# A change to a kernel

A Trainium2 kernel in raw Bass. Each change is traced through the code before it is run; then its result is given, and at the end why.

## The inputs

The reference program's inputs, by name, type and shape:

~~~text
x: float32 [12500, 128]
src: int32 [412500]
dst: int32 [412500]
edge_attr_64: float32 [412500, 64]
edge_weight: float32 [412500]
L0_gnn_W_msg_w: float32 [128, 192]
L0_gnn_W_msg_b: float32 [128]
L0_gnn_W_msg2_w: float32 [128, 128]
L0_gnn_W_msg2_b: float32 [128]
L0_gnn_W_apply_w: float32 [128, 256]
L0_gnn_W_apply_b: float32 [128]
L1_gnn_W_self: float32 [128, 128]
L1_gnn_b_self: float32 [128]
L1_gnn_W_nb: float32 [128, 128]
L1_gnn_b_nb: float32 [128]
L1_gnn_gamma: float32 [128]
L1_gnn_beta: float32 [128]
~~~

## The kernel

This version passes the check below. Parts that the changes do not touch are left out, as marked.

~~~python
import concourse.bass as bass
from concourse import mybir
from contextlib import ExitStack
F32 = mybir.dt.float32
BF16 = mybir.dt.bfloat16
I32 = mybir.dt.int32
ALU = mybir.AluOpType
ACT = mybir.ActivationFunctionType
AX = mybir.AxisListType
ds = bass.ds
P = 128
N = 12500
E = 412500
DE = 64
G = 4
T = -(-E // (P * G)) * G
EP = T * P
NG = T // G
NBODY = NG // 8
NPOOL = -(-NG // 8)
NPAIR = -(-NPOOL // 2)
NTF, NREST = divmod(N, P)
NBATCH = -(-(N + P) // (P * G))
NT = NBATCH * G
NP = NT * P
LEN = EP // P
PARTS = 8
FINAL = [min(T, (E - N + (c + 1) * G * P - 1) // P + 1) for c in range(NBATCH)]
X1_AT = -(-FINAL[0] // G) + 3
LAST_BODIES = X1_AT // 8
BIG = 3.4028234e38
LN_EPS = 1e-5
NORM_EPS = 1e-9
FILLS = -(-T // 512)
WS = ["wn", "wa1", "w2", "wa2", "wself", "wnb"]
BS = ["b_msg", "b2", "b_apply", "b_self", "b_nb", "gamma", "beta"]
def gnn(nc, x, edge_t, src_ring, dst_halo, dst_tiles, tile_base, weight_flat, mats, we, rows, out):
    p_table = nc.dram_tensor("p_table", (NP, P), F32, kind="Internal").ap()
    h_table = nc.dram_tensor("h_table", (NP, P), F32, kind="Internal").ap()
    ht_rows = nc.dram_tensor("ht_rows", (NBATCH * P, G * P), F32, kind="Internal").ap()
    self_rows = nc.dram_tensor("self_rows", (NP, P), F32, kind="Internal").ap()
    coef_flat = [nc.dram_tensor(n, (EP,), F32, kind="Internal").ap() for n in ("inv_flat", "alpha_flat")]
    with ExitStack() as ctx:
        def sb(name, shape, dt=F32):
            return ctx.enter_context(nc.sbuf_tensor(name, shape, dt))
        def sem(name):
            return ctx.enter_context(nc.semaphore(name))
        acc = sb("acc", [P, NP])
        xq = sb("xq", [P, NT, P])
        work = sb("work", [P, (10 * G + T // P + 1) * P])
        dloc = sb("dloc", [P, T])
        coef = sb("coef", [P, T])
        base = sb("base", [1, T], I32)
        rows_ring = sb("rows_ring", [P, 8 * G, P])
        idx = sb("idx", [P, 2, 16 * G], I32)
        onehot = sb("onehot", [P, 2, G * P])
        wmat = sb("wmat", [P, len(WS), P])
        we_sb = sb("we_sb", [2 * DE, P])
        brow = sb("brow", [P, len(BS), P])
        ident = sb("ident", [P, P])
        iota = sb("iota", [P, P])
        ones_b = sb("ones_b", [P, P], BF16)
        bias3 = sb("bias3", [P, 4, P], BF16)
        onec = sb("onec", [P, 1])
        zeroc = sb("zeroc", [P, 1])
        eps = sb("eps", [P, 1])
        unit_eps = sb("unit_eps", [P, 1])
        stat6 = sb("stat6", [P, NT, 6])
        mean = sb("mean", [P, NT])
        var = sb("var", [P, NT])
        sc_a = sb("sc_a", [P, NT])
# ... lines 72 to 77 left out
        def bias_rows(n):
            return bias3[:, bias_at[n]:bias_at[n] + 1, :].to_broadcast([P, G, P])
        def over4(n):
            return brow[:, BS.index(n):BS.index(n) + 1, :].to_broadcast([P, G, P])
        def four(ap):
            return ap.rearrange("p (t f) -> p t f", f=P)
        def flat(ap):
            return ap.rearrange("p t f -> p (t f)")
        def tiles(ap):
            return [ap[:, t * P:(t + 1) * P] for t in range(G)]
        def batch(c):
            return ds(c * (G * P), G * P)
        def q_rows(c):
            return xq[:, ds(c * G, G), :]
        def q_tile(c, t):
            return flat(xq[:, ds(c * G + t, 1), :])
        def u_tile(c, t):
            return acc[:, ds(c * (G * P) + t * P, P)]
        def of_tile(arr, c, t):
            return arr[:, ds(c * G + t, 1)]
        def scan_arrays(room):
            halo = room[:, 0:LEN + 2].bitcast(I32)
            eq = room[:, 3 * LEN + 2:3 * LEN + 2 + (LEN + 2) // 2].bitcast(BF16)[:, 0:LEN + 1]
            return halo, room[:, 0:LEN], room[:, LEN + 2:2 * LEN + 2], room[:, 2 * LEN + 2:3 * LEN + 2], eq
# ... lines 102 to 115 left out
        banks = [ctx.enter_context(nc.psum_tensor(f"bank{i}", [P, G * P], F32)) for i in range(8)]
# ... lines 117 to 121 left out
        names = """weights_loaded counts_in_loaded soft_in_loaded tile_arrays_loaded pad_zeroed constants_made
# ... lines 123 to 126 left out
            scalars_staged scalars_turned coef_filled sums_zeroed0 dloc_ready x_reloaded
            counts_made m1t_in_psum m1t_ready m2_in_psum m2_ready onehot0_ready sums0_in_psum sums0_added
            ht_loaded pre_in_psum pre_added x1_in_psum x1_added var1_ready root1_ready scale1_ready h2_ready sums_zeroed1
            h2_turned h2t_ready self_in_psum self_ready
# ... lines 131 to 133 left out
        S = {n: sem(n) for n in names}
# ... lines 135 to 137 left out
        s_x = [sem(f"x_loaded_{n}") for n in range(-(-NBATCH // 3))]
        s_rows = [[sem(f"rows{layer}_gathered_{k}") for k in range(8)] for layer in range(2)]
        s_idx = [S2["idx0_loaded"], S2["idx1_loaded"]]
        block = ctx.enter_context(nc.Block())
        def later(c, lag=1):
            return not isinstance(c, int) or c >= lag
        def each(eng, count, body):
            body(0)
            with eng.Fori(1, count) as c:
                body(c)
        def rounds(eng, body, slots, lag=0):
            for c in range(slots):
                body(c, c, 0)
            with eng.Fori(1, NBATCH // slots) as i:
                for h in range(slots):
                    body(slots * i + h, h, i)
            for c in range(NBATCH // slots * slots, NBATCH + lag):
                body(c, c % slots, c // slots)
        def pairs(eng, body, lag=0):
            rounds(eng, body, 2, lag)
        def used(slots, h):
            return (NBATCH - 1 - h) // slots + 1
        def has(c, lag=0):
            return not isinstance(c, int) or 0 <= c - lag < NBATCH
        def before(c, h, i):
            return c - 1, 1 - h, (i if h else i - 1)
        def bodies(eng, body, between=(), beside=None):
            between = dict(between)
            body(0)
            at = 1
            for stop in [*sorted(between), PRE]:
                for i in range(at, stop):
                    body(i)
                at = stop
                if stop in between:
                    between[stop]()
            beside = beside or body
            for i in range(PRE, PRE + NBATCH):
                beside(i)
            for i in range(PRE + NBATCH, NPOOL + 1):
                body(i)
        def closing(i, k, step):
            if isinstance(i, int) and i >= LAST_BODIES:
                step(8 * i + k - X1_AT)
        def live(i, k, lag):
            return not isinstance(i, int) or 0 <= 8 * i + k - lag < NG
        class Order:
            def __init__(self, eng, s):
                self.eng, self.s, self.start, self.n = eng, s, 0, 0
            def mark(self, ins):
                self.n += 1
                ins.then_inc(self.s, 1)
                return self.start + self.n
            def after(self, value):
                self.eng.wait_ge(self.s, value)
            def link(self, ins):
                self.n += 1
                ins.then_inc(self.s, 1)
                self.eng.wait_ge(self.s, self.start + self.n)
            def rounds(self, body, slots):
                start = self.start + self.n
                def counted(c, h, i):
                    self.start, self.n = start + c, 0
                    body(c, h, i)
                    assert self.n == 1
                rounds(self.eng, counted, slots)
                self.start, self.n = start + NBATCH, 0
        CHUNKS1 = [*(range(c, c + 2) for c in range(0, 20, 2)), *(range(c, c + 1) for c in range(20, NBATCH))]
        def columns(arr, chunk):
            return arr[:, chunk[0] * G:(chunk[-1] + 1) * G]
        STRIDE = 4
        at_step = [1 + STRIDE * (n + 1) for n in range(11)]
        PRE = at_step[-1] + 6
        PARTS0 = [range(c, min(c + 3, NBATCH)) for c in range(0, NBATCH, 3)]
        @block.sync
        def _(sp):
            def tiled(table, t0, t1):
                return table[t0 * P:t1 * P, :].rearrange("(t p) f -> p t f", p=P)
            def table_rows(table, c):
                return table[ds(c * (G * P), G * P), :].rearrange("(t p) f -> p t f", p=P)
            def load_x(n):
                t0, t1 = PARTS0[n][0] * G, min((PARTS0[n][-1] + 1) * G, NTF)
                sp.dma_start(xq[:, t0:t1, :], tiled(x, t0, t1)).then_inc(s_x[n], 16)
            load_x(0)
            sp.dma_start(brow[:, :, :].rearrange("p k f -> p (k f)"), rows.partition_broadcast(P)).then_inc(S["rows_loaded"], 16)
# ... lines 223 to 234 left out
            def store_p(c, h, i):
                if has(c):
                    sp.wait_ge(S["ht0_ready"], c + 1)
                    sp.dma_start(ht_rows[ds(c * P, P), :], ht0[h]).then_inc(S2["ht_stored"][h], 16)
                if has(c, 1):
                    c, h, i = before(c, h, i)
                    sp.wait_ge(S["p_ready"], c + 1)
                    sp.dma_start(table_rows(p_table, c), four(p_out[h])).then_inc(S2["p_stored"][h], 16)
            pairs(sp, store_p, lag=1)
            def store_scalars(n):
                sp.wait_ge(S["scalars_ready"], 2 * PARTS) if n else sp.wait_ge(S["counts_made"], 1)
                tot = (cnt_arrays, soft_arrays)[n][3]
                sp.dma_start(coef_flat[n].rearrange("(p l) -> p l", p=P), tot).then_inc(S["scalars_stored"], 16)
            def stage_scalars(n):
                whole = T // P
                sp.wait_ge(S["scalars_stored"], 16 * n + 16)
                sp.dma_start(stage[:, 0:whole, :], coef_flat[n][0:whole * P * P].rearrange("(b t e) -> t b e", t=P, e=P)).then_inc(S["scalars_staged"], 16)
                sp.dma_start(stage[0:T - whole * P, whole, :], coef_flat[n][whole * P * P:EP].rearrange("(t e) -> t e", e=P)).then_inc(S["scalars_staged"], 16)
            def load_idx(layer, pair):
                h = (pair + layer) % 2
                sp.dma_start(idx[:, h, :], src_ring[pair, :, :]).then_inc(s_idx[layer][h], 16)
            def loads0(i):
                edges0(i, i - PRE if isinstance(i, int) and 0 <= i - PRE < NBATCH else None)
            def load_pre(c):
                if later(c):
                    sp.wait_ge(S["pre_added"], c)
                sp.dma_start(ht_in, ht_rows[ds(c * P, P), :]).then_inc(S["ht_loaded"], 16)
                if not isinstance(c, int) or c < NBATCH - 1:
                    sp.dma_start(xq[:, ds(c * G, G), :], table_rows(x, c)).then_inc(S["x_reloaded"], 16)
                else:
                    sp.dma_start(xq[:, NTF - 1, :], x[(NTF - 1) * P:NTF * P, :]).then_inc(S["x_reloaded"], 16)
                    sp.dma_start(xq[0:NREST, NTF, :], x[NTF * P:N, :]).then_inc(S["x_reloaded"], 16)
            def edges0(i, beside=None):
                for chunk in range(4 * i, min(4 * i + 4, -(-NG // 2))):
                    if chunk >= 4:
                        sp.wait_ge(S["m1t_in_psum"], 2 * chunk - 6)
                    sp.dma_start(ef_ring[chunk % 4], edge_t[chunk, :, :]).then_inc(S2["edges_loaded"][chunk % 4], 16)
                if i >= 2 and i % 2 == 0 and i // 2 + 1 < NPAIR:
                    sp.wait_ge(S["m1t_in_psum"], 8 * i)
                    load_idx(0, i // 2 + 1)
                if beside is not None:
                    load_pre(beside)
            def load_soft():
                sp.wait_ge(S["coef_filled"], FILLS)
                sp.dma_start(soft_arrays[0], dst_halo).then_inc(S["soft_in_loaded"], 16)
                sp.dma_start(wgt, weight_flat.rearrange("(p l) -> p l", p=P)).then_inc(S["soft_in_loaded"], 16)
# ... lines 281 to 286 left out
            def reuse_x():
                sp.wait_ge(S["pad_zeroed"], 2)
                stage_scalars(1)
                loads0(PRE)
            for stop, what in ((2, load_soft), (at_step[-1] + 1, lambda: store_scalars(1)), (PRE, reuse_x)):
                for i in range(at, stop):
                    loads0(i)
# ... lines 294 to 303 left out
            def next_idx(i):
                if i >= 2 and i % 2 == 0 and i // 2 + 1 < NPAIR:
                    sp.wait_ge(S["sums1_in_psum"], 8 * i)
                    load_idx(1, i // 2 + 1)
            def beside1(c, h, i):
                if has(c):
                    if later(c, 2):
                        sp.wait_ge(S["h2_turned"], c - 1)
                    sp.dma_start(four(h2_in[h]), table_rows(h_table, c)).then_inc(S2["h2_loaded"][h], 16)
                if has(c, 2):
                    sp.wait_ge(S["self_ready"], c - 1)
                    sp.dma_start(table_rows(self_rows, c - 2), four(self_out[h])).then_inc(S2["self_stored"][h], 16)
                next_idx(c)
# ... lines 317 to 321 left out
            def load_self(c):
                if c >= 4:
                    sp.wait_ge(S["u_ready"], c - 3)
                sp.dma_start(four(self_in[c % 4]), table_rows(self_rows, c)).then_inc(S2["self_loaded"][c % 4], 16)
            def store_out(c):
                sp.wait_ge(S["fin_ready"], c + 1)
                done = S2["out_stored"][c % 4]
                if (c + 1) * G > NTF:
                    for t in range(c * G, NTF):
                        sp.dma_start(out[t * P:(t + 1) * P, :], four(fin[c % 4])[:, t - c * G, :]).then_inc(done, 16)
                    sp.dma_start(out[NTF * P:N, :], four(fin[c % 4])[0:NREST, NTF - c * G, :]).then_inc(done, 16)
                else:
                    sp.dma_start(table_rows(out, c), four(fin[c % 4])).then_inc(done, 16)
            for c in range(4):
                load_self(c)
            for i in range(NBATCH + 2, NPOOL):
                next_idx(i)
            ahead = 14
# ... lines 340 to 349 left out
        def _(pool):
# ... lines 351 to 362 left out
            def gather(layer, table, i):
# ... lines 364 to 368 left out
                for h in range(2):
                    for k in range(4):
                        if later(i):
                            pool.wait_ge(used, 8 * i + 4 * h + k - 7)
                        if h + k == 0 or later(i):
                            pool.sem_inc(S["pool_turns"], 1)
                        if not live(i, 4 * h + k, 0):
                            break
                        for j in range(G):
# ... lines 378 to 396 left out
        def _(act):
            act.wait_ge(S["constants_made"], 7)
            def root0(n):
                act.wait_ge(S["var0_ready"], n + 1)
                act.activation(columns(sc_a, PARTS0[n]), columns(var, PARTS0[n]), ACT.Sqrt, bias=eps[:, :], scale=1.0 / P).then_inc(S["root0_ready"], 1)
# ... lines 402 to 413 left out
                        act.wait_ge(S["p_in_psum"], c1 - 1)
                        act.wait_ge(S2["ht_stored"][h1], 16 * (c1 // 2))
                    act.activation(ht0[h1], ps_z[h1][:, :], ACT.Relu).then_inc(S["ht0_ready"], 1)
                if 0 <= c - 2 < NBATCH:
                    c2 = c - 2
                    act.wait_ge(S["p_in_psum"], c2 + 1)
                    if c2 >= 2:
                        act.wait_ge(S2["p_stored"][h], 16 * (c2 // 2))
                    act.activation(p_out[h], ps_m1t[h][:, :], ACT.Copy).then_inc(S["p_ready"], 1)
            root0(0)
            for n, part in enumerate(PARTS0):
                if n + 1 < len(PARTS0):
                    root0(n + 1)
                for c in part:
                    table_p(c)
            table_p(NBATCH)
            table_p(NBATCH + 1)
            def fill(n):
                for q in range(FILLS):
                    act.wait_ge(S["scalars_turned"], n * FILLS + q + 1)
                    width = min(512, T - 512 * q)
                    act.activation(coef[:, 512 * q:512 * q + width], ps_m1t[q % 2][:, 0:width], ACT.Copy).then_inc(S["coef_filled"], 1)
            def clear(a, z):
                act.activation(acc[:, a:z], zeroc[:, :].to_broadcast([P, z - a]), ACT.Copy).then_inc(S["sums_zeroed0"], 1)
            act.wait_ge(S["limits0_made"], 1)
            clear(0, LEN + 2)
            act.wait_ge(S["counts_made"], 1)
            clear(LEN + 2, 2 * LEN + 2)
            clear(3 * LEN + 2, NP)
            act.wait_ge(S["dloc_ready"], 1)
            act.wait_ge(S["scalars_stored"], 16)
            clear(2 * LEN + 2, 3 * LEN + 2)
            fill(0)
            def layer0(i):
                for k in range(8):
                    if live(i, k, 0):
                        g, slot = 8 * i + k, k % 2
                        act.wait_ge(S["m1t_in_psum"], g + 1)
                        if later(g, 2):
                            act.wait_ge(S["m2_in_psum"], g - 1)
                        act.activation(m1t_sb[slot], ps_m1t[slot][:, :], ACT.Relu).then_inc(S["m1t_ready"], 1)
                    if live(i, k, 1):
                        g, slot = 8 * i + k - 1, (k + 1) % 2
                        act.wait_ge(S["m2_in_psum"], g + 1)
                        if later(g, 2):
                            act.wait_ge(S["sums0_in_psum"], g - 1)
                        act.activation(m2_sb[slot], ps_m2[slot][:, :], ACT.Relu).then_inc(S["m2_ready"], 1)
                    closing(i, k, x1_step)
            def x1_step(s):
                for n, chunk in enumerate(CHUNKS1):
                    if chunk[-1] == s - 3:
                        act.wait_ge(S["var1_ready"], n + 1)
                        act.activation(columns(sc_a, chunk), columns(var, chunk), ACT.Sqrt, bias=eps[:, :], scale=1.0 / P).then_inc(S["root1_ready"], 1)
                c = s - 6
                if 0 <= c < NBATCH:
                    h, n = c % 2, [c in chunk for chunk in CHUNKS1].index(True)
                    act.wait_ge(S["scale1_ready"], n + 1)
                    if c >= 2:
                        act.wait_ge(S2["h2_stored"][h], 16 * (c // 2))
                    for t in range(G):
                        at = c * G + t
                        ins = act.activation(four(h2_out[h])[:, t, :], xq[:, at, :], ACT.Relu, bias=mean[:, at:at + 1], scale=sc_a[:, at:at + 1])
                    ins.then_inc(S["h2_ready"], 1)
                    act.wait_ge(S["h2_ready"], c + 1)
                    act.dma_start(h_table[c * G * P:(c + 1) * G * P, :].rearrange("(t p) f -> p t f", p=P), four(h2_out[h])).then_inc(S2["h2_stored"][h], 16)
            def exponentials():
                act.wait_ge(S["less_max_ready"], PARTS)
                act.activation(wgt, wgt, ACT.Exp).then_inc(S["exp_ready"], 1)
            bodies(act, layer0, {at_step[4]: exponentials})
            for s in range(8 * (NPOOL + 1) - X1_AT, NBATCH + 6):
                x1_step(s)
            fill(1)
            def self_part(c, h, i):
                act.wait_ge(S["h2_turned"], c + 1)
                if later(c, 2):
                    act.wait_ge(S["self_in_psum"], c - 1)
                act.activation(h2t[h], ps_m1t[h][:, :], ACT.Copy).then_inc(S["h2t_ready"], 1)
                act.wait_ge(S["self_in_psum"], c + 1)
                if later(c, 2):
                    act.wait_ge(S2["self_stored"][h], 16 * i)
                act.activation(self_out[h], ps_m2[h][:, :], ACT.Copy).then_inc(S["self_ready"], 1)
            for c in range(NBATCH):
                self_part(c, c % 2, c // 2)
            def four_of(arr, c):
                return arr[:, c * G:(c + 1) * G]
            order = Order(act, S["scalar_order"])
            def tail_step(s):
                c = s
                if 0 <= c < NBATCH:
                    act.wait_ge(S["sums1_added"], FINAL[c])
                    if c >= 2:
                        act.wait_ge(S["norms_in_psum"], c - 1)
                    act.activation(squares[c % 2], acc[:, c * G * P:(c + 1) * G * P], ACT.Square).then_inc(S["squares_ready"], 1)
                c = s - 1
                if 0 <= c < NBATCH:
                    act.wait_ge(S["norms_in_psum"], c + 1)
                    act.activation(four_of(sc_a, c), four_of(ps_norm, c), ACT.Sqrt).then_inc(S["norm_root_ready"], 1)
                c = s - 5
                if 0 <= c < NBATCH:
                    act.wait_ge(S["unit_arg_ready"], c + 1)
                    order.link(act.activation(four_of(sc_b, c), four_of(sc_b, c), ACT.Sqrt))
                    act.activation(four_of(sc_b, c), four_of(sc_b, c), ACT.Square, bias=unit_eps[:, :]).then_inc(S["unit_root_ready"], 1)
                c = s - 7
                if 0 <= c < NBATCH:
                    act.wait_ge(S["var2_ready"], c + 1)
                    act.activation(four_of(sc_b, c), four_of(sc_b, c), ACT.Sqrt, scale=1.0 / P).then_inc(S["root2_ready"], 1)
                c = s - 9
                if 0 <= c < NBATCH:
                    act.wait_ge(S["scale2_ready"], c + 1)
                    for at in range(c * G, c * G + G):
                        tile = acc[:, at * P:(at + 1) * P]
                        ins = act.activation(tile, tile, ACT.Identity, bias=mean[:, at:at + 1], scale=sc_b[:, at:at + 1])
                    ins.then_inc(S["rows2_ready"], 1)
            for s in range(NBATCH + 9):
                tail_step(s)
        @block.vector
        def _(dve):
            order = Order(dve, S["vector_order"])
            link = order.link
            def row_stats(src, c):
                dve.sem_inc(S["vector_turns"], 1)
                for t in range(G):
                    ins = dve.bn_stats(flat(stat6[:, ds(c * G + t, 1), :]), src(c, t))
                return ins
            def mean_and_var():
                me, se, mo, so = (stat6[:, :, n] for n in (1, 2, 4, 5))
                link(dve.tensor_tensor(mean[:, :], me, mo, ALU.subtract))
                link(dve.tensor_tensor(mean[:, :], mean[:, :], mean[:, :], ALU.mult))
                link(dve.scalar_tensor_tensor(var[:, :], mean[:, :], P / 4.0, se, ALU.mult, ALU.add))
                link(dve.tensor_tensor(var[:, :], var[:, :], so, ALU.add))
                link(dve.tensor_scalar(var[:, :], var[:, :], 1.0 / P, None, ALU.mult))
                link(dve.tensor_tensor(mean[:, :], me, mo, ALU.add))
                link(dve.tensor_scalar(mean[:, :], mean[:, :], 0.5, None, ALU.mult))
            def normalise(dst, src, c, scale):
                for t in range(G):
                    ins = dve.tensor_scalar(dst(t), src(c, t), of_tile(mean, c, t), of_tile(scale, c, t), ALU.subtract, ALU.mult)
                return ins
# ... lines 551 to 553 left out
            def cuts(n):
                return [(i * LEN // n, (i + 1) * LEN // n) for i in range(n)]
            def scan(dst, mask, data, op0, op1, initial, back, n):
                way = slice(None, None, -1) if back else slice(None)
                for a, z in cuts(n)[way]:
                    link(dve.tensor_tensor_scan(dst[:, a:z][:, way], mask[:, a:z][:, way], data[:, a:z][:, way], initial, op0, op1))
                    initial = dst[:, a:a + 1] if back else dst[:, z - 1:z]
# ... lines 561 to 583 left out
            def equalities(arrays, n):
                halo, _, _, _, eq = arrays
                for a, z in cuts(n):
                    z += z == LEN
                    link(dve.tensor_tensor(eq[:, a:z], halo[:, a + 1:z + 1], halo[:, a:z], ALU.is_equal))
            def forward(arrays, mask, data, op0, op1, initial, n):
                carried_scan(arrays[2], mask, data, op0, op1, initial, False, n)
            def back_over(arrays, n):
                _, _, fwd, tot, eq = arrays
                same_after = eq[:, 1:LEN + 1]
                for a, z in cuts(n):
                    link(dve.scalar_tensor_tensor(fwd[:, a:z], same_after[:, a:z], 0.0, fwd[:, a:z], ALU.is_equal, ALU.mult))
                carried_scan(tot, same_after, fwd, ALU.mult, ALU.add, 0.0, True, n)
            def raw_stats(n, chunk):
                me, se, mo, so = (stat6[:, chunk[0] * G:(chunk[-1] + 1) * G, j] for j in (1, 2, 4, 5))
                mu, v = columns(mean, chunk), columns(var, chunk)
                link(dve.tensor_tensor(mu, me, mo, ALU.subtract))
                link(dve.scalar_tensor_tensor(v, mu, P / 4.0, mu, ALU.mult, ALU.mult))
                link(dve.tensor_tensor(v, v, se, ALU.add))
                return mu, v, me, mo, so
            def shift_and_scale(chunk):
                r, mu = columns(sc_a, chunk), columns(mean, chunk)
                link(dve.reciprocal(r, r))
                return dve.scalar_tensor_tensor(mu, mu, -0.5, r, ALU.mult, ALU.mult)
# ... lines 608 to 619 left out
            def stats0(n):
                dve.wait_ge(s_x[n], 16 if n < len(PARTS0) - 1 else 32)
                for c in PARTS0[n]:
                    for at in range(c * G, c * G + G):
                        ins = dve.bn_stats(stat6[:, at, :], xq[:, at, :])
                link(ins)
                mu, v, me, mo, so = raw_stats(n, PARTS0[n])
                link(dve.tensor_tensor(mu, me, mo, ALU.add))
                dve.tensor_tensor(v, v, so, ALU.add).then_inc(S["var0_ready"], 1)
            def norm0(n):
                dve.wait_ge(S["root0_ready"], n + 1)
                link(shift_and_scale(PARTS0[n]))
                dve.sem_inc(S["scale0_ready"], 1)
                for c in PARTS0[n]:
                    if c >= 2:
                        dve.wait_ge(S["normed0_turned"], c - 1)
                    for t in range(G - 1):
                        at = c * G + t
                        ins = dve.tensor_scalar(normed0[c % 2][:, t, :], xq[:, at, :], sc_a[:, at:at + 1], mean[:, at:at + 1], ALU.mult, ALU.add)
                    ins.then_inc(S["normed0_ready"], 1)
# ... lines 640 to 658 left out
            def limits():
                dve.wait_ge(S["soft_in_loaded"], 32)
                equalities(soft_arrays, PARTS)
                for a, z in cuts(PARTS):
                    link(dve.tensor_scalar(lim[:, a:z], same_before[:, a:z], 2.0, -1.0, ALU.mult, ALU.add))
                    link(dve.tensor_scalar(lim[:, a:z], lim[:, a:z], BIG, None, ALU.mult))
            def less_max():
                for a, z in cuts(PARTS):
                    dve.tensor_tensor(wgt[:, a:z], wgt[:, a:z], tot[:, a:z], ALU.subtract).then_inc(S["less_max_ready"], 1)
            def forward_sums():
                dve.wait_ge(S["exp_ready"], 1)
                forward(soft_arrays, same_before, wgt, ALU.mult, ALU.add, 0.0, PARTS)
            def invert(n):
                for a, z in cuts(2 * PARTS)[n * PARTS // 2:(n + 1) * PARTS // 2]:
                    link(dve.reciprocal(tot[:, a:z], tot[:, a:z]))
                    dve.tensor_tensor(tot[:, a:z], tot[:, a:z], wgt[:, a:z], ALU.mult).then_inc(S["scalars_ready"], 1)
            def clear_last_tiles():
                dve.wait_ge(S["scalars_stored"], 32)
                dve.memset(xq[:, NTF:NT, :], 0.0).then_inc(S["pad_zeroed"], 1)
            steps = [limits,
                     lambda: forward(soft_arrays, lim, wgt, ALU.min, ALU.max, -BIG, PARTS),
                     lambda: back_over(soft_arrays, PARTS),
                     less_max,
                     lambda: None,
                     forward_sums,
                     lambda: back_over(soft_arrays, PARTS),
                     lambda: invert(0), lambda: invert(1), lambda: invert(2), lambda: invert(3)]
            def bases(group):
                _, at = nc.values_load_multi_w_load_instructions(
                    base[0:1, ds(G * group, G)], engines=[mybir.EngineType.DVE], min_val=0, max_val=N,
                    skip_runtime_bounds_check_because="destinations are nodes or N")
                return at
            def sums_and_onehots(layer, i, k, lag_sum, lag_hot, in_psum, added, hot):
                slots = (2, 4)[layer]
                adds, hots = live(i, k, lag_sum), live(i, k, lag_hot)
                gs, gh = 8 * i + k - lag_sum, 8 * i + k - lag_hot
                if adds:
                    at = bases(gs)
                    dve.wait_ge(in_psum, gs + 1)
                for j in range(G):
                    if adds:
                        if later(gs * G + j):
                            dve.wait_ge(added, gs * G + j)
                        win = acc[:, ds(at[j], P)]
                        dve.tensor_tensor(win, win, ps_sum[layer][k % slots][:, j * P:(j + 1) * P], ALU.add).then_inc(added, 1)
                    if hots:
                        t = gh * G + j
                        ins = dve.tensor_scalar(hot_slots[layer][k % slots][:, j * P:(j + 1) * P], iota[:, :], dloc[:, ds(t, 1)], coef[:, ds(t, 1)],
                                                ALU.is_equal, ALU.mult)
                if hots:
                    ins.then_inc(hot, 1)
            def x1_sum(c):
                dve.wait_ge(S["x1_in_psum"], c + 1)
                rows4 = xq[:, c * G:c * G + G, :]
                dve.tensor_tensor(rows4, rows4, four(ps_z[c % 2][:, :]), ALU.add).then_inc(S["x1_added"], 1)
            def x1_scale(n, chunk):
                dve.wait_ge(S["root1_ready"], n + 1)
                shift_and_scale(chunk).then_inc(S["scale1_ready"], 1)
            def x1_step(s):
                s -= 1
                if 0 <= s < NBATCH:
                    x1_sum(s)
                for n, chunk in enumerate(CHUNKS1):
                    if chunk[-1] == s - 3:
                        x1_scale(n, chunk)
                if 0 <= s - 1 < NBATCH:
                    dve.wait_ge(S["x1_added"], s)
                    for t in range(G):
                        at = (s - 1) * G + t
                        ins = dve.bn_stats(stat6[:, at, :], xq[:, at, :])
                    for n, chunk in enumerate(CHUNKS1):
                        if chunk[-1] == s - 1:
                            link(ins)
                            mu, v, me, mo, so = raw_stats(n, chunk)
                            link(dve.tensor_tensor(mu, me, mo, ALU.add))
                            dve.tensor_tensor(v, v, so, ALU.add).then_inc(S["var1_ready"], 1)
            def layer0(i):
                for k in range(8):
                    sums_and_onehots(0, i, k, 2, 0, S["sums0_in_psum"], S["sums0_added"], S["onehot0_ready"])
                    closing(i, k, x1_step)
            def layer0_and_pre(i):
                c = i - PRE
                layer0(i)
                dve.wait_ge(S["pre_in_psum"], c + 1)
                dve.wait_ge(S["x_reloaded"], 16 * c + (32 if isinstance(c, int) and c == NBATCH - 1 else 16))
                dve.tensor_tensor(q_rows(c), q_rows(c), four(ps_z[0][:, :]), ALU.add).then_inc(S["pre_added"], 1)
            dve.wait_ge(S["coef_filled"], FILLS)
            dve.wait_ge(S["sums_zeroed0"], 4)
            inverse_cuts = [0, *range(128, T, 194)]
            inverse = Order(dve, S["inverse_order"])
            def invert_counts(n):
                a, z = inverse_cuts[n], (*inverse_cuts[1:], T)[n]
                inverse.link(dve.reciprocal(coef[:, a:z], coef[:, a:z]))
            between = {n: lambda n=n: invert_counts(n) for n in range(1, len(inverse_cuts))}
            for at, step in [*zip(at_step, steps), (at_step[-1] + 3, clear_last_tiles)]:
                between[at] = (lambda step=step, n=at: (invert_counts(n), step())) if at in between else step
            invert_counts(0)
            bodies(dve, layer0, between, beside=layer0_and_pre)
            def four_of(arr, c):
                return arr[:, c * G:(c + 1) * G]
            marks = {}
            def tail_step(s):
                def batch_at(lag):
                    return s - lag if 0 <= s - lag < NBATCH else None
                inv, raw, arg, scl, gam, fin_c = (batch_at(lag) for lag in (2, 4, 6, 8, 10, 11))
                parts_of = {c: [stat6[:, c * G:(c + 1) * G, j] for j in range(6)] for c in (raw, inv) if c is not None}
                if inv is not None:
                    root = four_of(sc_a, inv)
                    dve.wait_ge(S["norm_root_ready"], inv + 1)
                    marks["inv"] = order.mark(dve.tensor_scalar(root, root, NORM_EPS, None, ALU.add))
                if fin_c is not None:
                    c = fin_c
                    dve.wait_ge(S["scaled_ready"], c + 1)
                    if c >= 4:
                        dve.wait_ge(S2["out_stored"][c % 4], 16 * (c // 4))
                    dve.tensor_tensor(four(fin[c % 4]), four(acc[:, c * G * P:(c + 1) * G * P]), xq[:, c * G:(c + 1) * G, :], ALU.add).then_inc(S["fin_ready"], 1)
                if inv is not None:
                    order.after(marks["inv"])
                    marks["inv"] = order.mark(dve.reciprocal(root, root))
                if raw is not None:
                    diff, me, se, both_parts, mo, so = parts_of[raw]
                    mu, v, r2 = four_of(mean, raw), four_of(var, raw), four_of(sc_b, raw)
                    order.after(marks["stats", raw])
                    marks["diff"] = order.mark(dve.tensor_tensor(diff, me, mo, ALU.subtract))
                    marks["parts"] = order.mark(dve.tensor_tensor(both_parts, se, so, ALU.add))
                    marks["mu"] = order.mark(dve.tensor_tensor(mu, me, mo, ALU.add))
                if gam is not None:
                    dve.wait_ge(S["rows2_ready"], gam + 1)
                    rows4 = four(acc[:, gam * G * P:(gam + 1) * G * P])
                    dve.tensor_tensor(rows4, rows4, over4("gamma"), ALU.mult).then_inc(S["scaled_ready"], 1)
                if raw is not None:
                    order.after(marks["mu"])
                    marks["v"] = order.mark(dve.scalar_tensor_tensor(v, diff, P / 4.0, diff, ALU.mult, ALU.mult))
                    marks["r2"] = order.mark(dve.scalar_tensor_tensor(r2, mu, P / 4.0, mu, ALU.mult, ALU.mult))
                if inv is not None:
                    c = inv
                    order.after(marks["inv"])
                    dve.wait_ge(S["nb_in_psum"], c + 1)
                    dve.wait_ge(S2["self_loaded"][c % 4], 16 * (c // 4) + 16)
                    for t in range(G):
                        at = c * G + t
                        ins = dve.scalar_tensor_tensor(acc[:, at * P:(at + 1) * P], ps_nb[c % 3][:, t * P:(t + 1) * P], sc_a[:, at:at + 1],
                                                       four(self_in[c % 4])[:, t, :], ALU.mult, ALU.add)
                    ins.then_inc(S["u_ready"], 1)
                if raw is not None:
                    order.after(marks["r2"])
                    marks["v"] = order.mark(dve.tensor_tensor(v, v, both_parts, ALU.add))
                stats = batch_at(3)
                if stats is not None:
                    dve.wait_ge(S["u_ready"], stats + 1)
                    for at in range(stats * G, stats * G + G):
                        ins = dve.bn_stats(stat6[:, at, :], acc[:, at * P:(at + 1) * P])
                    marks["stats", stats] = order.mark(ins)
                if raw is not None:
                    order.after(marks["v"])
                    dve.tensor_tensor(r2, r2, v, ALU.add).then_inc(S["unit_arg_ready"], 1)
                if scl is not None:
                    scale, mu_s = four_of(sc_b, scl), four_of(mean, scl)
                    dve.wait_ge(S["root2_ready"], scl + 1)
                    marks["scale"] = order.mark(dve.reciprocal(scale, scale))
                if arg is not None:
                    root, v_a = four_of(sc_b, arg), four_of(var, arg)
                    dve.wait_ge(S["unit_root_ready"], arg + 1)
                    dve.scalar_tensor_tensor(root, root, LN_EPS * P, v_a, ALU.mult, ALU.add).then_inc(S["var2_ready"], 1)
                if scl is not None:
                    order.after(marks["scale"])
                    dve.scalar_tensor_tensor(mu_s, mu_s, -0.5, scale, ALU.mult, ALU.mult).then_inc(S["scale2_ready"], 1)
            def layer1(i):
                for k in range(8):
                    sums_and_onehots(1, i, k, 4, 0, S["sums1_in_psum"], S["sums1_added"], S["onehot1_ready"])
                    closing(i, k, lambda s: tail_step(s - 4))
            dve.wait_ge(S["coef_filled"], 2 * FILLS)
            dve.wait_ge(S["sums_zeroed1"], NBATCH)
            dve.sem_inc(S["vector_turns"], 1)
            def beside1(i):
                layer1(i)
                dve.tensor_tensor(q_rows(i), q_rows(i), over4("beta"), ALU.add)
            for i in range(NBATCH):
                beside1(i)
            for i in range(NBATCH, NPOOL + 1):
                layer1(i)
            for s in range(8 * (NPOOL + 1) - X1_AT - 4, NBATCH + 11):
                tail_step(s)
        @block.tensor
        def _(pe):
            def turn(dst, src):
                for d, s in zip(tiles(dst), src):
                    ins = pe.transpose(d, s, ident[:, :])
                return ins
            def products(dst, pairs_of, bias=None):
                if bias is not None:
                    pe.matmul(four(dst), ones_b[:, :], bias_rows(bias), start=True, stop=False)
                for t in range(G):
                    for n, (left, right) in enumerate(pairs_of):
                        ins = pe.matmul(tiles(dst)[t], left[t], right[t] if isinstance(right, list) else right,
                                        start=bias is None and n == 0,
                                        stop=n == len(pairs_of) - 1 and (bias is None or t == G - 1))
                return ins
            def carry(n, back):
                pe.wait_ge(S["ends_ready"], n)
                pe.matmul(ps_z[0][0:1, 0:P], keep[:, 2:3], ident[:, :], start=True, stop=True)
                pe.matmul(ps_z[0][0:1, P:2 * P], keep[:, back:back + 1], ident[:, :], start=True, stop=True).then_inc(S["ends_turned"], 1)
                pe.wait_ge(S["carry_ready"], n)
                at = (3 if back else 2) * P
                pe.matmul(ps_z[1][:, 0:1], rowk[0:1, at:at + P], onec[0:1, 0:1], start=True, stop=True).then_inc(S["carry_turned"], 1)
                pe.wait_ge(S["ends_read"], n)
                pe.wait_ge(S["carry_read"], n)
            pe.wait_ge(S["constants_made"], 7)
            pe.wait_ge(S["weights_loaded"], 48)
            pe.wait_ge(S["bias_ready"], 1)
            def table_p(c, h, i):
                if has(c):
                    pe.wait_ge(S["normed0_ready"], c + 1)
                    pe.wait_ge(S["fourth0_ready"], c + 1)
                    if later(c, 2):
                        pe.wait_ge(S["ht0_ready"], c - 1)
                    turn(ps_z[h][:, :], [normed0[h][:, t, :] for t in range(G)]).then_inc(S["normed0_turned"], 1)
                if has(c, 1):
                    c, h, i = before(c, h, i)
                    pe.wait_ge(S["ht0_ready"], c + 1)
                    if later(c, 2):
                        pe.wait_ge(S["p_ready"], c - 1)
                    products(ps_m1t[h][:, :], [(tiles(ht0[h]), w["wn"])], "b_msg").then_inc(S["p_in_psum"], 1)
            pairs(pe, table_p, lag=1)
            def fill(n):
                pe.wait_ge(S["scalars_staged"], 32 * n + 32)
                for q in range(FILLS):
                    if n * FILLS + q > 1:
                        pe.wait_ge(S["coef_filled"], n * FILLS + q - 1)
                    for j in range(4 * q, min(4 * q + 4, T // P + 1)):
                        h = min(P, T - j * P)
                        ins = pe.transpose(ps_m1t[q % 2][:, (j % 4) * P:(j % 4) * P + h], stage[0:h, j, :], ident[0:h, 0:h])
                    ins.then_inc(S["scalars_turned"], 1)
            carry(1, 0)
            carry(2, 1)
            fill(0)
            pe.wait_ge(S["coef_filled"], FILLS)
            def layer0(i):
                for k in range(8):
                    if live(i, k, 0):
                        g, slot = 8 * i + k, k % 2
                        pe.wait_ge(s_rows[0][k], 64 * i + 64)
                        if later(g, 2):
                            pe.wait_ge(S["m1t_ready"], g - 1)
                        for j in range(G):
                            pe.matmul(tiles(ps_m1t[slot])[j], rows_ring[:, G * k + j, :], ident[:, :], start=j == 0, stop=False, is_transpose=True)
                        chunk, rows_of = k // 2, slice(DE * (k // 4), DE * (k // 4) + DE)
                        pe.wait_ge(S2["edges_loaded"][chunk], 16 * i + 16)
                        pe.matmul(ps_m1t[slot][:, :], we_sb[rows_of, :], ef_ring[chunk][:, slot * 512:slot * 512 + 512], start=False, stop=True).then_inc(S["m1t_in_psum"], 1)
                    if live(i, k, 1):
                        g, slot = 8 * i + k - 1, (k + 1) % 2
                        pe.wait_ge(S["m1t_ready"], g + 1)
                        if later(g, 2):
                            pe.wait_ge(S["m2_ready"], g - 1)
                        products(ps_m2[slot][:, :], [(tiles(m1t_sb[slot]), w["w2"])], "b2").then_inc(S["m2_in_psum"], 1)
                    if live(i, k, 2):
                        g, slot = 8 * i + k - 2, k % 2
                        pe.wait_ge(S["m2_ready"], g + 1)
                        pe.wait_ge(S["onehot0_ready"], g + 1)
                        if later(g, 2):
                            pe.wait_ge(S["sums0_added"], 4 * g - 4)
                        products(ps_agg[slot][:, :], [(tiles(m2_sb[slot]), tiles(onehot[:, slot, :]))]).then_inc(S["sums0_in_psum"], 1)
                    closing(i, k, x1_product)
            def x1_product(c):
                if 0 <= c < NBATCH:
                    pe.wait_ge(S["sums0_added"], FINAL[c])
                    if c == 0:
                        pe.wait_ge(S["pre_added"], NBATCH)
                    if c >= 2:
                        pe.wait_ge(S["x1_added"], c - 1)
                    products(ps_z[c % 2][:, :], [(tiles(acc[:, c * G * P:(c + 1) * G * P]), w["wa2"])]).then_inc(S["x1_in_psum"], 1)
            def layer0_and_pre(i):
                c = i - PRE
                layer0(i)
                pe.wait_ge(S["ht_loaded"], 16 * c + 16)
                if later(c):
                    pe.wait_ge(S["pre_added"], c)
                products(ps_z[0][:, :], [(tiles(ht_in), w["wa1"])], "b_apply").then_inc(S["pre_in_psum"], 1)
            between = {}
            for n, (step, back) in enumerate(((1, 0), (2, 1), (5, 0), (6, 1))):
                between[at_step[step]] = lambda n=n, back=back: carry(3 + n, back)
            bodies(pe, layer0, between, beside=layer0_and_pre)
            fill(1)
            pe.wait_ge(S["coef_filled"], 2 * FILLS)
            def layer1(i):
                for k in range(8):
                    if live(i, k, 0):
                        g, slot = 8 * i + k, k % 4
                        pe.wait_ge(s_rows[1][k], 64 * i + 64)
                        pe.wait_ge(S["onehot1_ready"], g + 1)
                        if later(g, 4):
                            pe.wait_ge(S["sums1_added"], 4 * g - 12)
                        products(ps_sum[1][slot][:, :], [([rows_ring[:, G * k + j, :] for j in range(G)], tiles(hot_slots[1][slot]))]).then_inc(S["sums1_in_psum"], 1)
                    closing(i, k, neighbours)
            def neighbours(c):
                if 0 <= c < NBATCH:
                    pe.wait_ge(S["squares_ready"], c + 1)
                    if c >= 1:
                        pe.wait_ge(S["norm_root_ready"], c)
                    for t in range(G):
                        at = c * G + t
                        ins = pe.matmul(ps_norm[:, at:at + 1], squares[c % 2][:, t * P:(t + 1) * P], onec[:, :], start=True, stop=True)
                    ins.then_inc(S["norms_in_psum"], 1)
                    if c >= 3:
                        pe.wait_ge(S["u_ready"], c - 2)
                    products(ps_nb[c % 3][:, :], [(tiles(acc[:, c * G * P:(c + 1) * G * P]), w["wnb"])]).then_inc(S["nb_in_psum"], 1)
            def beside1(c, h, i):
                pe.wait_ge(S2["h2_loaded"][h], 16 * i + 16)
                if later(c, 2):
                    pe.wait_ge(S["h2t_ready"], c - 1)
                turn(ps_m1t[h][:, :], tiles(h2_in[h])).then_inc(S["h2_turned"], 1)
                layer1(c)
                pe.wait_ge(S["h2t_ready"], c + 1)
                if later(c, 2):
                    pe.wait_ge(S["self_ready"], c - 1)
                products(ps_m2[h][:, :], [(tiles(h2t[h]), w["wself"])], "b_sn").then_inc(S["self_in_psum"], 1)
            for c in range(NBATCH):
                beside1(c, c % 2, c // 2)
            for i in range(NBATCH, NPOOL + 1):
                layer1(i)
_ARGS = ["x", "edge_t", "src_ring", "dst_halo", "dst_tiles", "tile_base", "weight_flat", "mats", "we", "rows"]
def kernel(x, src, dst, edge_attr_64, edge_weight, L0_gnn_W_msg_w, L0_gnn_W_msg_b, L0_gnn_W_msg2_w, L0_gnn_W_msg2_b,
           L0_gnn_W_apply_w, L0_gnn_W_apply_b, L1_gnn_W_self, L1_gnn_b_self, L1_gnn_W_nb, L1_gnn_b_nb, L1_gnn_gamma,
           L1_gnn_beta):
    import numpy as np
    import concourse.bacc as bacc
    from concourse.bass_utils import run_bass_kernel_spmd as run
    c = np.ascontiguousarray
    pad = EP - E
    dst_pad = np.pad(np.asarray(dst), (0, pad), constant_values=N)
    src_pad = np.pad(np.asarray(src), (0, pad))
    ends = np.pad(dst_pad, 1, constant_values=-1)
    edges = np.pad(np.asarray(edge_attr_64), ((0, pad), (0, 0)))
    wm, wa = np.asarray(L0_gnn_W_msg_w), np.asarray(L0_gnn_W_apply_w)
    arrays = {
# ... lines 994 to 1007 left out
    ins = [nc.dram_tensor(f"in_{n}", arrays[n].shape, mybir.dt.from_np(arrays[n].dtype), kind="ExternalInput").ap() for n in _ARGS]
    out = nc.dram_tensor("rows_out", (N, P), F32, kind="ExternalOutput").ap()
# ... lines 1010 to 1013 left out
~~~

## The check

Each version is built for the chip and then run in the instruction-level simulator with its race detector on. The run must end, and the outputs must be finite and agree with the reference within bounds. A version can fail by a data race, a semaphore race, a deadlock, NaN or inf, wrong values, a read of memory that it has not written, or a refusal by the build. The simulator fills memory that was never written with NaN and refuses most reads of bytes that still belong to an earlier tile. The race detector takes semaphore waits and drains, with what follows from them, as order. Queue order serves between TensorE's matmuls and transposes, except in the row-tile case below; on another engine it does not order a compute instruction's write after an earlier compute instruction's read, whatever the distance. It also counts as data races, when nothing orders them, two engines on one PSUM bank and 32-partition quadrant, reads included; two matmuls from different row tiles of one tiling mode into one bank and quadrant; and two Pool instructions in which different Q7 cores both read or both write the same 16 partitions, the cores being counted from each operand's start partition. A wait on an engine's compute instruction covers its earlier compute instructions. Most reads of SBUF or PSUM bytes last written under another tensor's name are refused, padding included.

## Change 1, to the kernel above

~~~diff
--- before.py
+++ after.py
@@ -27,6 +27,7 @@
 PARTS = 8
 FINAL = [min(T, (E - N + (c + 1) * G * P - 1) // P + 1) for c in range(NBATCH)]
 X1_AT = -(-FINAL[0] // G) + 3
+X0_AT = X1_AT + 2
 LAST_BODIES = X1_AT // 8
 BIG = 3.4028234e38
 LN_EPS = 1e-5
@@ -176,9 +177,9 @@
                 beside(i)
             for i in range(PRE + NBATCH, NPOOL + 1):
                 body(i)
-        def closing(i, k, step):
-            if isinstance(i, int) and i >= LAST_BODIES:
-                step(8 * i + k - X1_AT)
+        def closing(i, k, step, at):
+            if i >= LAST_BODIES:
+                step(8 * i + k - at)
         def live(i, k, lag):
             return not isinstance(i, int) or 0 <= 8 * i + k - lag < NG
         class Order:
@@ -452,13 +453,13 @@
                         if later(g, 2):
                             act.wait_ge(S["m2_in_psum"], g - 1)
                         act.activation(m1t_sb[slot], ps_m1t[slot][:, :], ACT.Relu).then_inc(S["m1t_ready"], 1)
-                    if live(i, k, 1):
-                        g, slot = 8 * i + k - 1, (k + 1) % 2
+                    if live(i, k, 2):
+                        g, slot = 8 * i + k - 2, k % 2
                         act.wait_ge(S["m2_in_psum"], g + 1)
                         if later(g, 2):
                             act.wait_ge(S["sums0_in_psum"], g - 1)
                         act.activation(m2_sb[slot], ps_m2[slot][:, :], ACT.Relu).then_inc(S["m2_ready"], 1)
-                    closing(i, k, x1_step)
+                    closing(i, k, x1_step, X0_AT)
             def x1_step(s):
                 for n, chunk in enumerate(CHUNKS1):
                     if chunk[-1] == s - 3:
@@ -480,7 +481,7 @@
                 act.wait_ge(S["less_max_ready"], PARTS)
                 act.activation(wgt, wgt, ACT.Exp).then_inc(S["exp_ready"], 1)
             bodies(act, layer0, {at_step[4]: exponentials})
-            for s in range(8 * (NPOOL + 1) - X1_AT, NBATCH + 6):
+            for s in range(8 * (NPOOL + 1) - X0_AT, NBATCH + 6):
                 x1_step(s)
             fill(1)
             def self_part(c, h, i):
@@ -734,8 +735,8 @@
                             dve.tensor_tensor(v, v, so, ALU.add).then_inc(S["var1_ready"], 1)
             def layer0(i):
                 for k in range(8):
-                    sums_and_onehots(0, i, k, 2, 0, S["sums0_in_psum"], S["sums0_added"], S["onehot0_ready"])
-                    closing(i, k, x1_step)
+                    sums_and_onehots(0, i, k, 4, 2, S["sums0_in_psum"], S["sums0_added"], S["onehot0_ready"])
+                    closing(i, k, x1_step, X0_AT)
             def layer0_and_pre(i):
                 c = i - PRE
                 layer0(i)
@@ -754,6 +755,8 @@
                 between[at] = (lambda step=step, n=at: (invert_counts(n), step())) if at in between else step
             invert_counts(0)
             bodies(dve, layer0, between, beside=layer0_and_pre)
+            for s in range(8 * (NPOOL + 1) - X0_AT, NBATCH + 5):
+                x1_step(s)
             def four_of(arr, c):
                 return arr[:, c * G:(c + 1) * G]
             marks = {}
@@ -826,7 +829,7 @@
             def layer1(i):
                 for k in range(8):
                     sums_and_onehots(1, i, k, 4, 0, S["sums1_in_psum"], S["sums1_added"], S["onehot1_ready"])
-                    closing(i, k, lambda s: tail_step(s - 4))
+                    closing(i, k, lambda s: tail_step(s - 4), X1_AT)
             dve.wait_ge(S["coef_filled"], 2 * FILLS)
             dve.wait_ge(S["sums_zeroed1"], NBATCH)
             dve.sem_inc(S["vector_turns"], 1)
@@ -905,20 +908,20 @@
                         chunk, rows_of = k // 2, slice(DE * (k // 4), DE * (k // 4) + DE)
                         pe.wait_ge(S2["edges_loaded"][chunk], 16 * i + 16)
                         pe.matmul(ps_m1t[slot][:, :], we_sb[rows_of, :], ef_ring[chunk][:, slot * 512:slot * 512 + 512], start=False, stop=True).then_inc(S["m1t_in_psum"], 1)
-                    if live(i, k, 1):
-                        g, slot = 8 * i + k - 1, (k + 1) % 2
+                    if live(i, k, 2):
+                        g, slot = 8 * i + k - 2, k % 2
                         pe.wait_ge(S["m1t_ready"], g + 1)
                         if later(g, 2):
                             pe.wait_ge(S["m2_ready"], g - 1)
                         products(ps_m2[slot][:, :], [(tiles(m1t_sb[slot]), w["w2"])], "b2").then_inc(S["m2_in_psum"], 1)
-                    if live(i, k, 2):
-                        g, slot = 8 * i + k - 2, k % 2
+                    if live(i, k, 4):
+                        g, slot = 8 * i + k - 4, k % 2
                         pe.wait_ge(S["m2_ready"], g + 1)
                         pe.wait_ge(S["onehot0_ready"], g + 1)
                         if later(g, 2):
                             pe.wait_ge(S["sums0_added"], 4 * g - 4)
                         products(ps_agg[slot][:, :], [(tiles(m2_sb[slot]), tiles(onehot[:, slot, :]))]).then_inc(S["sums0_in_psum"], 1)
-                    closing(i, k, x1_product)
+                    closing(i, k, x1_product, X0_AT)
             def x1_product(c):
                 if 0 <= c < NBATCH:
                     pe.wait_ge(S["sums0_added"], FINAL[c])
@@ -949,7 +952,7 @@
                         if later(g, 4):
                             pe.wait_ge(S["sums1_added"], 4 * g - 12)
                         products(ps_sum[1][slot][:, :], [([rows_ring[:, G * k + j, :] for j in range(G)], tiles(hot_slots[1][slot]))]).then_inc(S["sums1_in_psum"], 1)
-                    closing(i, k, neighbours)
+                    closing(i, k, neighbours, X1_AT)
             def neighbours(c):
                 if 0 <= c < NBATCH:
                     pe.wait_ge(S["squares_ready"], c + 1)
~~~

### Trace

1. Hunks in diff order.
   - `X0_AT = X1_AT + 2` is a new constant.
   - `closing` gains an `at` argument and loses its `isinstance` test.
   - ACT layer 0: the m2 Relu goes from lag 1 to lag 2 (`m1t_sb`, `m2_sb`, `ps_m2`), `closing` uses `X0_AT`, and the ACT epilogue starts from `X0_AT`.
   - DVE layer 0: adds go from lag 2 to 4 and one-hots from 0 to 2 (`onehot`, `ps_agg`, `acc`). A new DVE loop of `x1_step` follows `bodies`.
   - DVE layer 1: `closing` gets `X1_AT`.
   - PE layer 0: m2 goes to lag 2, sums go to lag 4, and `closing` uses `X0_AT`. PE layer 1 gets `X1_AT`.

2. Constants. T = 806·4 = 3224, NG = 806, NPOOL = 101, NBATCH = 25 and PRE = 1+44+6 = 51. FINAL[0] = 400511//128 + 1 = 3129, so X1_AT = 783+3 = 786, X0_AT = 788 and LAST_BODIES = 98. Bodies run i = 0..101, that is steps s = 0..815. The largest lag is 4 and the last group is 805, so the last live step is 809, inside the bodies.

3. `closing` without `isinstance`: could `i` be a loop register? `bodies` uses Python `range` everywhere (`for i in range(at, stop)`, `beside(i)`), and the layer 1 loops do too. The comparison is always between ints. All five printed callers pass four arguments. The pool program is partly left out, and whether it calls `closing` cannot be read.

4. Parity of the slots. With lag 2, `g = 8 * i + k - 2` and `slot = k % 2` agree, since 8i−2 is even. With lag 4 the same holds for `ps_agg[slot]`, `m2_sb[slot]` and `onehot[:, slot, :]`. DVE picks `k % slots` with slots 2 for both `gs = s-4` and `gh = s-2`, which matches. The definition tying `ps_sum[0]` to `ps_agg` and `hot_slots[0]` to `onehot` is left out.

5. `m1t_sb`: can Relu 1 of group s overwrite rows that m2(s−2) still reads? ACT waits `S["m2_in_psum"], g - 1`, that is s−1 completions, which includes m2(s−2). For s = 2 the wait is 1, which is m2(0), issued in PE step 2 after m1t(2). Covered. `ps_m1t` is rewritten by PE at s only after `m1t_ready` ≥ s−1, which is Relu 1 of s−2.

6. `ps_m2` and `m2_sb`. PE at s writes `ps_m2` for g = s−2 after `m2_ready` ≥ s−3, so Relu 2 of s−4 has read the bank. ACT's Relu 2 of s−2 waits `m2_in_psum` ≥ s−1 and `sums0_in_psum` ≥ s−3, so sums(s−4), the last reader of that `m2_sb` slot, is complete. At s = 100 these are groups 98 and 96, both even slots. The distance of two is kept on each side.

7. `onehot`: DVE at step s writes the slot of group s−2, last read by sums(s−4). No explicit wait precedes the one-hot. However, `if adds:` runs first, with `dve.wait_ge(in_psum, gs + 1)` = s−3 for gs = s−4, in the same step. That is exactly the needed reader. At s = 2 and 3 there is no earlier group. At s = 806 and 807 (one-hots of 804 and 805) adds of 802 and 803 are live, so the wait stands.

8. `ps_agg`: PE writes group s−4 after `sums0_added` ≥ 4(s−4)−4 = 4(s−5), which is all four adds of groups 0..s−6. That drains the same bank. A DVE read and a PE write of one bank are thus ordered, as the Trainium skill's PSUM page requires per bank and quadrant.

9. Is there a cycle among the three engines? PE step s needs: Relu 1 of s−2 (ACT step s−2), Relu 2 of s−4 (ACT step s−2), one-hot s−4 (DVE step s−2) and adds s−6 (DVE step s−2). ACT step s needs m1t(s), m2(s−2) and sums(s−4), all PE step s. DVE step s needs sums(s−4), PE step s. Every edge goes to the same PE step or two steps back. First trip: PE step 0 and 1 need nothing from ACT or DVE in layer 0. At s = 4, sums(0) needs Relu 2 of 0 from ACT step 2 and one-hot 0 from DVE step 2. No cycle among these.

10. Body boundaries. DVE reaches a `between` step after body stop−1, needing sums(8·stop−5), PE step 8·stop−1, before PE's `carry`. ACT's `exponentials` at body 17 needs `less_max` from DVE's body 13, and `forward_sums` is at body 21. In the beside bodies, DVE waits `pre_in_psum` after its own `layer0(i)`, and PE issues that product after its `layer0(i)`. SP's `load_pre(c)` waits `pre_added` c from DVE body i−1, whose edge chunks are already issued. `carried_scan` is partly left out; the printed `carry` side keeps its order.

11. `coef`. One-hots now come two steps later, while `invert_counts(n)` stays before body n. Body n reads at most tile 32n+23, and cut n reaches 128+194n, so inversion precedes the reads. Could ACT's `fill(1)` overwrite `coef` under the last one-hots? PE waits `onehot0_ready` ≥ 806 at step 809 before `fill(1)`, and ACT waits `scalars_turned`. The delayed readers are covered. PE's first `fill(1)` transposes into `ps_m1t` follow its wait on `m1t_ready` ≥ 806.

12. x1 products. PE step 788+c waits `FINAL[c]` = 3129+4c, capped at 3224. For c = 0 the tile is in group 782, added at DVE step 786. For c = 23, 3221 is in group 805, added at 809, against PE step 811. For c = 24 it is 3224, also 809, against 812. Reuse of `ps_z[c % 2]` waits `x1_added` ≥ c−1, made at DVE x1 step c−1. DVE's `x1_sum(c)` is at x1 step c+1, after PE's x1 step c.

13. Epilogues. Step 815 gives x1 step 27. ACT continues with range(816−788, 31) = 28, 29, 30. h2 for c = 24 falls at 30, so none is lost. DVE continues with 28, 29; after `s -= 1` these are 27 and 28. At 27 `chunk[-1] == s - 3` gives 24, the last `x1_scale`; at 28 nothing matches. The last `var1_ready` comes at DVE 26, the last root at ACT 27, the last scale at DVE 28. ACT's h2 steps 28, 29 and 30 (c = 22, 23, 24) need scales from DVE 26, 27 and 28. Counts are complete and no back edge appears.

14. Neighbours of the new DVE loop. `shift_and_scale` uses `link` on the same `Order`, counted in Python ints, so values stay increasing. The next DVE waits are `coef_filled` 2·FILLS and `sums_zeroed1`. ACT's `fill(1)` comes after its x1 loop, which needs scale 28, already issued on DVE before that wait. The printed order therefore does not jam. PE's layer 1 sums wait `onehot1_ready`, a DVE instruction later than all of x1's `ps_z` reads.

15. Layer 1. Passing `X1_AT` keeps `neighbours` and `tail_step` at their old steps, and the DVE range still subtracts `X1_AT`. The zeroing of `acc` for layer 1 and lines of `gather` are left out; their waits are named counts that still reach the same totals.

16. Weighing. All lags shift while the two-slot distances and parities hold, the epilogue covers x1 step 28, and no operand changes kind or shape. The riskiest access is the one-hot write two steps after the start, closed by `dve.wait_ge(in_psum, gs + 1)` in the same step. The residual doubt is the left-out pool order. The forecast is a pass.

Verdict before the run: it passes the check (chance of passing: 88 in 100).

### Result

The version passed the check. It also gave the right result on a Trainium2 chip.

## Why change 1 passed

A near version deadlocked:

~~~text
DeadlockException: Deadlock detected!
simulate(): machine quiescent with 40 timeline(s) still parked — deadlock:
  core 0 I-111689: parked on SemWait { wait: SyncWait { sync_type: semaphore, id: 135, ant_name: Some("coef_filled"), wait_mode: sem_ge_imm, wait_value: Some(8), wait_reg: None }, receive_overhead_ns: 29 }
~~~

From that version to this one:

~~~diff
--- before.py
+++ after.py
@@ -756,4 +756,6 @@
             invert_counts(0)
             bodies(dve, layer0, between, beside=layer0_and_pre)
+            for s in range(8 * (NPOOL + 1) - X0_AT, NBATCH + 5):
+                x1_step(s)
             def four_of(arr, c):
                 return arr[:, c * G:(c + 1) * G]
~~~

The change delays layer 0's closing steps by two: `X0_AT` is 788, where `X1_AT` was 786. `bodies` still ends at step 8·101+7 = 815, so `closing` now reaches only x1 step 27. On DVE, `x1_step` subtracts one, so step 27 runs with s = 26 and scales batch 23. Batch 24 needs s = 27, that is step 28. The new loop, `range(8 * (NPOOL + 1) - X0_AT, NBATCH + 5)`, supplies steps 28 and 29. In the passing kernel the bodies reached step 29, so no such loop was needed.

The near version lacks only this loop. `CHUNKS1` has 15 chunks, so `scale1_ready` stops at 14, while ACT at step 30 waits for 15 and never reaches `fill(1)`. FILLS is 7, so `coef_filled` stays at 7. PE in `fill(1)` at q = 2 waits for 7 + 2 − 1 = 8, which matches the message's `coef_filled` and `Some(8)`; that the parked instruction is this PE wait is likely, since no engine is named. The rule comes from the code: every counted wait needs its increment.

The lag shifts hold for a separate reason: in `sums_and_onehots`, the wait `dve.wait_ge(in_psum, gs + 1)` for group s−4 precedes the one-hot that rewrites that slot.

The trace in hindsight. The forecast was right. Step 13 decided it: it found DVE steps 28 and 29 and placed the last `x1_scale` in the first of them, the scale that the near version never makes. Step 10 is false in "`exponentials` at body 17 needs `less_max` from DVE's body 13, and `forward_sums` is at body 21". With `at_step[n]` = 1 + 4(n + 1), `exponentials` is at 21, `less_max` at 17 and `forward_sums` at 25; the order is the same. Steps 3, 4, 10 and 15 touched left-out lines: the pool program, the `ps_sum[0]` and `hot_slots[0]` definitions, `carried_scan`, and the layer 1 zeroing with `gather`. The passing run settles those doubts for this version in the simulator, and the chip run gave the right result.

To carry over. When a change delays the start of steps that run inside a fixed number of loop bodies, recount on each engine the last step reached and check that an epilogue supplies every remaining increment that another engine waits for.
